# A change to a kernel

A Trainium2 kernel in raw Bass. Each change is traced through the code before it is run; then its result is given, and at the end why.

## The inputs

From the reference program:

~~~python
kernel_name = 'mk_decoder_preln_d2_seqx_r8_765c23'
~~~

The reference program's inputs, by name, type and shape:

~~~text
x: float32 [16, 64, 128]
ctx_1024: float32 [16, 64, 128]
fside_BxSx4_0: float32 [16, 64, 4]
L0_attn_Wr: float32 [1024, 128]
L0_attn_br: float32 [1024]
L0_attn_Wk: float32 [1024, 128]
L0_attn_bk: float32 [1024]
L0_attn_Wv: float32 [1024, 128]
L0_attn_bv: float32 [1024]
L0_attn_Wo: float32 [128, 1024]
L0_attn_bo: float32 [128]
L0_attn_time_decay: float32 [1024]
L0_attn_U: float32 [1024]
L0_xattn_Wq: float32 [1024, 128]
L0_xattn_bq: float32 [1024]
L0_xattn_Wk: float32 [1024, 128]
L0_xattn_bk: float32 [1024]
L0_xattn_Wv: float32 [1024, 128]
L0_xattn_bv: float32 [1024]
L0_xattn_Wo: float32 [128, 1024]
L0_xattn_bo: float32 [128]
L0_xattn_Wg: float32 [16, 8]
L0_xattn_bg: float32 [16]
L0_ffn_w_gate: float32 [384, 128]
L0_ffn_w_up: float32 [384, 128]
L0_ffn_w_down: float32 [128, 384]
L1_attn_W_qkv: float32 [128, 384]
L1_attn_b_qkv: float32 [384]
L1_xattn_Wq: float32 [128, 16, 8]
L1_xattn_Wk: float32 [128, 16, 8]
L1_xattn_Wv: float32 [128, 16, 8]
L1_xattn_Wo: float32 [16, 8, 128]
L1_ffn_rhs: float32 [128, 128]
~~~

## The kernel

This version passes the check below. Parts that the changes do not touch are left out, as marked.

~~~python
import math
from contextlib import ExitStack
import numpy as np
import concourse.bass as bass
from concourse import mybir
F32 = mybir.dt.float32
BF16 = mybir.dt.bfloat16
ALU = mybir.AluOpType
ACT = mybir.ActivationFunctionType
AX = mybir.AxisListType
P = 128
B, S, D = 16, 64, 128
TOK = B * S
HALF = TOK // 2
TILES = TOK // P
H = 16
NCH = 8
HID = 3
BLK = 32
LN_EPS = 1e-5
MAGIC = 12582912.0
QMAX16 = 32767.0
TWO_PI_HI = 6.28125
TWO_PI_LO = 2.0 * math.pi - 6.28125
PI_IN = 3.1415925
CONST_COLS = dict(ident=128, mean=128, t_rem=64, scan_mask=512, head_mask=8, half_mask=2, q_delta=16, pick=135, j_mask=8, phase=1,
                  turn=1)
PAR_COLS = dict(br=8, bk=8, bv=8, td=8, u=8, bo=1, xbq=8, xbk=8, xbv=8, xbo=1, bg=2, wg=16, abq=1, abk=1, abv=16,
                box_n=256)
def offsets(cols):
    at, found = 0, {}
    for name, n in cols.items():
        found[name] = (at, at + n)
        at += n
    return found, at
CONST_AT, CONST_N = offsets(CONST_COLS)
PAR_AT, PAR_N = offsets(PAR_COLS)
class Semaphores:
    pass
def build_program(nc, xT, ctxT, boxes, rkvo, par_in, const_in, xw_in, ffn_in, l1_in, out, g_scratch):
    with ExitStack() as ctx:
        def sb(name, shape, dt=F32):
            return ctx.enter_context(nc.sbuf_tensor(name, shape, dt))
        def sem(name):
            return ctx.enter_context(nc.semaphore(name))
        pA, pB, pC, pD = (ctx.enter_context(nc.psum_tensor(n, [P, 1024], F32)) for n in ("pA", "pB", "pC", "pD"))
        x = sb("x", [P, TOK])
        xn = sb("xn", [P, TOK])
# ... lines 49 to 54 left out
        ffn_w = sb("ffn_w", [P, 9 * P])
# ... lines 56 to 59 left out
        small = sb("small", [P, 256])
        arena_a = sb("arena_a", [P, 18752])
        arena_b = sb("arena_b", [P, 13000])
        def c(name):
            a, b = CONST_AT[name]
            return const[:, a:b]
        def p(name, i=None, n=1):
            a, b = PAR_AT[name]
            return par[:, a:b] if i is None else par[:, bass.ds(a + i, n)]
        ident, mean_w = c("ident"), c("mean")
        def carver(arena):
            at = [0]
            def carve(n):
                at[0] += n
                assert at[0] <= arena.shape[1], at[0]
                return arena[:, at[0] - n:at[0]]
            return carve
# ... lines 77 to 102 left out
        pt_x = [ca(1024).rearrange("p (c t) -> p c t", c=NCH) for _ in range(2)]
        on_x = [ca(1024) for _ in range(2)]
        ot_x = [ca(1024).rearrange("p (c t) -> p c t", c=NCH) for _ in range(2)]
        cf = carver(arena_b)
        gate = cf(HID * TOK)
        up = cf(HID * TOK)
        sig = cf(HID * TOK)
        fx = cf(TOK)
        wq_t = cf(9 * P)
        ffn_wT = cf(9 * P)
        wq_s = cf(36)
        wq_r = cf(36)
        cl = carver(arena_b)
        xb1 = [cl(P) for _ in range(2)]
        q1 = [cl(2 * P).rearrange("p (b g n) -> p b g n", b=2, g=2) for _ in range(2)]
        km1 = [cl(8 * P).rearrange("p (h t) -> p h t", h=8) for _ in range(2)]
        v1 = [[cl(H * 9).rearrange("p (c s d) -> p c s d", c=8, s=2) for _ in range(2)] for _ in range(2)]
        s1 = [cl(1024) for _ in range(2)]
        pt1 = [cl(1024).rearrange("p (c t) -> p c t", c=8) for _ in range(2)]
        on1 = [cl(P) for _ in range(2)]
        om1 = [cl(1024).rearrange("p (d j h) -> p d j h", d=8, j=8) for _ in range(2)]
        ot1 = [cl(P) for _ in range(2)]
        cq = carver(arena_a)
        xt = cq(TOK)
        xct = cq(TOK)
# ... lines 128 to 143 left out
        s.ffn_in = sem("ffn_in")
# ... lines 145 to 157 left out
        s.dve_step = sem("dve_step")
# ... lines 159 to 177 left out
        s.ln_rstd = sem("ln_rstd")
        s.ln_done = sem("ln_done")
# ... lines 180 to 213 left out
        s.s_done = sem("s_done")
        s.t_psum = sem("t_psum")
        s.pt_done = sem("pt_done")
        s.o_psum = sem("o_psum")
        s.o_inv = sem("o_inv")
        s.on_done = sem("on_done")
        s.to_psum = sem("to_psum")
        s.ot_done = sem("ot_done")
        s.wo_psum = sem("wo_psum")
        s.x2_done = sem("x2_done")
        s.ones_set = sem("ones_set")
        s.f_amax = sem("f_amax")
        s.f_tr = sem("f_tr")
        s.f_gmax = sem("f_gmax")
        s.f_bc = sem("f_bc")
        s.f_rec = sem("f_rec")
        s.f_q1 = sem("f_q1")
        s.f_q3 = sem("f_q3")
        s.w_q = sem("w_q")
        s.w_tr = sem("w_tr")
        s.w_done = sem("w_done")
        s.h_psum = sem("h_psum")
        s.h_done = sem("h_done")
        s.h_sig = sem("h_sig")
        s.h_o = sem("h_o")
        s.x3_done = sem("x3_done")
        s.xb_done = sem("xb_done")
        s.a_qk = sem("a_qk")
        s.a_q = sem("a_q")
        s.a_kd = sem("a_kd")
        s.a_vp = sem("a_vp")
# ... lines 245 to 283 left out
        def half(t, h):
            return t[:, h * HALF:(h + 1) * HALF]
        def heads(t, n=H):
            return t.rearrange("p (h k) -> p h k", h=n)
        def cols(t, n):
            return t.unsqueeze(2).to_broadcast([t.shape[0], t.shape[1], n])
        def rows(t, n):
            return t.unsqueeze(1).to_broadcast([t.shape[0], n, t.shape[1]])
        def o_place(cc):
            return (pD, 130 * cc) if cc < 3 else (pD, 512 + 130 * (cc - 3)) if cc < 6 else (pB, 512 + 130 * (cc - 6))
        block = ctx.enter_context(nc.Block())
        def run_steps(eng, step):
            step(0, 0, True, True, False, False)
            step(1, 1, True, True, True, False)
            with eng.Fori(2, TILES - 3, 2) as t:
                step(t, 0, True, True, True, True)
                step(t + 1, 1, True, True, True, True)
            step(TILES - 2, 0, True, True, True, True)
            step(TILES - 1, 1, False, True, True, True)
            step(TILES, 0, False, False, True, True)
            step(TILES + 1, 1, False, False, False, True)
        def run_tiles(eng, step):
            step(0, 0, False, True)
            with eng.Fori(1, TILES - 2, 2) as t:
                step(t, 1, True, True)
                step(t + 1, 0, True, True)
            step(TILES - 1, 1, True, False)
        def run_chunks(eng, step):
            for n in range(4):
                step(n, n // 2, n % 2, n // 2 % 2, True, n > 0, n)
            with eng.Fori(2, NCH - 1, 2) as ch:
                for j in range(4):
                    step(2 * ch + j, ch + j // 2, j % 2, j // 2 % 2, True, True, 99)
            step(2 * NCH, NCH, 0, 0, False, True, 99)
# ... lines 318 to 360 left out
        def _(pe):
            def mm(o, l, r, start=True, stop=True, **kw):
                return nc.tensor.matmul(o, l, r, start=start, stop=stop, **kw)
            def layer_norm(n, ready):
                ready()
                for h in range(2):
                    mm(half(pA, h), mean_w, half(x, h)).then_inc(s.ln_mean, 1)
                for h in range(2):
                    pe.wait_ge(s.ln_sq, 2 * n + h + 1)
                    mm(half(pB, h), mean_w, half(sq, h)).then_inc(s.ln_var, 1)
            def ready0():
                pe.wait_ge(s.x_in, 32)
                pe.wait_ge(s.const_in, 16)
# ... lines 374 to 410 left out
            pe.wait_ge(s.y_done, 2 * NCH)
            mm(half(pD, 1), w_o[1], y_sb[1], start=False, stop=False, skip_group_check=True).then_inc(s.o_acc, 1)
            layer_norm(1, lambda: pe.wait_ge(s.x1_done, 2))
            pe.wait_ge(s.xw_in, 16)
            wq, wk, wv, wo = (xw[:, 1024 * i:1024 * (i + 1)] for i in range(4))
# ... lines 416 to 418 left out
            pe.wait_ge(s.bo2_done, 1)
            pe.wait_ge(s.ln_done, 4)
            def x_q(t):
                for cc in range(NCH):
                    last = mm(pA[:, cc * P:(cc + 1) * P], wq[:, cc * P:(cc + 1) * P], xn[:, bass.ds(t * P, P)])
                last.then_inc(s.q_psum, 1)
            def x_k(t, u):
                pe.wait_ge(ctx_in[u], 8 * t + 16 - 8 * u)
                for cc in range(NCH):
                    last = mm(pC[:, cc * P:(cc + 1) * P], wk[:, cc * P:(cc + 1) * P], ctx_b[u])
                last.then_inc(s.kx_psum, 1)
            def x_v(t, u):
                pe.wait_ge(s.kx_done, 2 * t + 2)
                for sl in range(2):
                    last = mm(half(pC, sl), ctx_b[u], wv[:, 512 * sl:512 * sl + 512])
                last.then_inc(s.vx_psum, 1)
            def x_out_transposed(t, u):
                pe.wait_ge(s.on_done, t + 1)
                for cc in range(NCH):
                    last = nc.tensor.transpose(pB[:, cc * P:(cc + 1) * P], on_x[u][:, cc * P:(cc + 1) * P], ident)
                last.then_inc(s.to_psum, 1)
            def x_wo(t, u):
                pe.wait_ge(s.ot_done, t + 1)
                for cc in range(NCH):
                    last = mm(pD[:, 0:P], wo[:, cc * P:(cc + 1) * P], ot_x[u][:, cc, :], start=cc == 0, stop=cc == NCH - 1)
                last.then_inc(s.wo_psum, 1)
            def xattn(t, u, prev, nxt):
# ... lines 446 to 472 left out
                if prev:
                    pe.wait_ge(s.x2_done, t)
                for b in range(2):
                    for cc in range(NCH):
                        bank, at = o_place(cc)
                        last = mm(bank[64 * b:64 * b + 64, at:at + 130], pt_x[u][:, cc, 64 * b:64 * b + 64],
                                  v_bd[u][b][:, cc, :, :])
                last.then_inc(s.o_psum, 1)
            x_q(0)
            x_k(0, 0)
            x_v(0, 0)
            run_tiles(pe, xattn)
            x_out_transposed(TILES - 1, 1)
            x_wo(TILES - 1, 1)
            layer_norm(2, lambda: pe.wait_ge(s.x2_done, TILES))
            pe.wait_ge(s.w_q, 1)
            for j in range(9):
                dst = (pC, pD)[j // 8][:, (j % 8) * P:(j % 8 + 1) * P]
                last = nc.tensor.transpose(dst, wq_t[:, j * P:(j + 1) * P], ident)
            last.then_inc(s.w_tr, 1)
            def spread_max(n):
                pe.wait_ge(s.f_amax, n + 1)
                nc.tensor.transpose(pD[0:1, 512:640], small[:, 0:1], ident).then_inc(s.f_tr, 1)
                pe.wait_ge(s.f_gmax, n + 1)
                mm(pD[:, 640:641], ones_row, small[0:1, 1:2]).then_inc(s.f_bc, 1)
            ones_row = c("mean")[0:1, :]
            spread_max(0)
            pe.wait_ge(s.f_q3, 1)
            pe.wait_ge(s.w_done, 1)
            banks = [half(pA, 0), half(pA, 1), half(pB, 0), half(pB, 1), half(pC, 0), half(pC, 1)]
            for k in range(2):
                for j in range(2 * HID):
                    if k:
                        pe.wait_ge(s.h_done, j + 1)
                    mm(banks[j], ffn_wT[:, (k * HID + j // 2) * P:(k * HID + j // 2 + 1) * P],
                       half(fx, j % 2)).then_inc(s.h_psum, 1)
            for n in range(1, 5):
                spread_max(n)
            pe.wait_ge(s.h_o, 1)
            for h in range(2):
                for j in range(HID):
                    last = mm(half(pA, h), ffn_wT[:, (6 + j) * P:(7 + j) * P],
                              gate[:, j * TOK + h * HALF:j * TOK + (h + 1) * HALF], start=j == 0, stop=j == HID - 1)
                last.then_inc(s.h_psum, 1)
            def attention(base, cross):
                wq1, wk1, wv1 = ((l1w[:, (3 * cross + i) * P:(3 * cross + i + 1) * P]) for i in range(3))
                def project(t, u, first):
                    n = base + t
                    if cross:
                        pe.wait_ge(ctx1_in[u], 8 * t + 16 - 8 * u)
                    else:
                        pe.wait_ge(s.xb_done, t + 1)
                    if not first:
# ... lines 526 to 528 left out
                    mm(pC[:, 512:640], wq1, xn[:, bass.ds(t * P, P)])
                    mm(pC[:, 640:768], wk1, xb1[u]).then_inc(s.a_qk, 1)
                    mm(pC[:, 0:P], xb1[u], wv1).then_inc(s.a_vp, 1)
                def step(t, u, nxt, now, prev, prev2):
                    v, n = 1 - u, base + t
# ... lines 534 to 542 left out
                    if prev2 and cross:
                        pe.wait_ge(s.a_on, n - 1)
                        if not static or t >= 3:
                            pe.wait_ge(s.a_x, n - 2)
                        nc.tensor.transpose(pD[:, 0:P], on1[u], ident).then_inc(s.a_to, 1)
                    if prev:
                        pe.wait_ge(s.a_pt, 2 * n)
# ... lines 550 to 560 left out
                    if prev2 and cross:
                        pe.wait_ge(s.a_ot, t - 1)
                        mm(pD[:, P:2 * P], l1w[:, 6 * P:7 * P], ot1[u]).then_inc(s.a_wo, 1)
                    if prev2 and not cross:
                        pe.wait_ge(s.a_om, n - 1)
# ... lines 566 to 581 left out
            pe.wait_ge(s.l1_in, 16)
            layer_norm(3, lambda: pe.wait_ge(s.x3_done, 2))
            pe.wait_ge(s.ln_done, 8)
            step, project = attention(0, 0)
            project(0, 0, True)
            run_steps(pe, step)
            layer_norm(4, lambda: pe.wait_ge(s.a_x, TILES))
            pe.wait_ge(s.ln_done, 10)
            step, project = attention(TILES, 1)
            project(0, 0, False)
# ... lines 592 to 618 left out
        def _(act):
            def layer_norm(n):
                for h in range(2):
                    act.wait_ge(s.ln_xc, 2 * n + h + 1)
                    nc.scalar.activation(half(sq, h), half(xc, h), ACT.Square).then_inc(s.ln_sq, 1)
                for h in range(2):
                    act.wait_ge(s.ln_var, 2 * n + h + 1)
                    nc.scalar.activation(half(sq, h), half(pB, h), ACT.Ln, bias=eps[:]).then_inc(s.ln_ln, 1)
                    act.wait_ge(s.ln_ln, 2 * n + h + 1)
                    nc.scalar.activation(half(sq, h), half(sq, h), ACT.Exp, scale=-0.5).then_inc(s.ln_rstd, 1)
            TABLES = "natural_log_exp_and_others"
# ... lines 630 to 632 left out
            def side(t, h):
                return t[:, 2048 * h:2048 * h + 2048]
# ... lines 635 to 637 left out
            for h in range(2):
# ... lines 639 to 644 left out
                nc.scalar.activation(side(turns, h), side(feat, h), ACT.Identity, scale=100.0 / (2 * math.pi),
                                     bias=c("turn")).then_inc(s.box_t, 1)
            for h in range(2):
                act.wait_ge(s.box_cl, h + 1)
# ... lines 649 to 651 left out
            def rwkv(n, ch, h, u, front, back, n_static):
                if front:
# ... lines 654 to 656 left out
                    if n_static >= 2:
                        act.wait_ge(s.sume_done, n - 1)
                    nc.scalar.activation(e_sh[h][:, 1:HALF + 1], z_sb[h], ACT.Exp, bias=p("bk", ch)).then_inc(s.e_done, 1)
                    act.wait_ge(s.par_set, 3)
                    act.wait_ge(s.k_psum, n1)
# ... lines 662 to 666 left out
                if back:
                    act.wait_ge(s.d_done, n)
                    nc.scalar.activation(er[1 - h], er[1 - h], ACT.Ln).then_inc(s.d_log, 1)
                    act.wait_ge(s.d_log, n)
                    nc.scalar.activation(er[1 - h], er[1 - h], ACT.Exp, scale=-1.0).then_inc(s.d_inv, 1)
                if front:
                    act.wait_ge(s.par_set, 3)
# ... lines 674 to 692 left out
            def x_values(t, u):
                act.wait_ge(s.vx_psum, t + 1)
                for b in range(2):
                    for sl in range(2):
                        nc.scalar.activation(v_bd[u][b][64 * sl:64 * sl + 64, :, sl, 0:64],
                                             pC[64 * b:64 * b + 64, 512 * sl:512 * sl + 512]
                                             .rearrange("p (c d) -> p c d", c=NCH), ACT.Copy).then_inc(s.vx_done, 1)
            def x_out(t, u):
                act.wait_ge(s.to_psum, t + 1)
                nc.scalar.activation(ot_x[u].rearrange("p c t -> p (c t)"), pB[:, :], ACT.Copy).then_inc(s.ot_done, 1)
            def xattn(t, u, prev, nxt):
                if prev:
                    x_out(t - 1, 1 - u)
                act.wait_ge(s.t_psum, t + 1)
                nc.scalar.activation(pt_x[u].rearrange("p c t -> p (c t)"), pB[:, :], ACT.Exp).then_inc(s.pt_done, 1)
                if nxt:
                    if prev:
                        act.wait_ge(s.o_psum, t)
                    x_values(t + 1, 1 - u)
            x_values(0, 0)
            run_tiles(act, xattn)
            x_out(TILES - 1, 1)
            layer_norm(2)
            act.wait_ge(s.w_tr, 1)
            nc.scalar.activation(ffn_wT[:, 0:1024], pC[:, :], ACT.Copy)
            nc.scalar.activation(ffn_wT[:, 1024:1152], pD[:, 0:P], ACT.Copy).then_inc(s.w_done, 1)
            banks = [half(pA, 0), half(pA, 1), half(pB, 0), half(pB, 1), half(pC, 0), half(pC, 1)]
            for k in range(2):
                for j in range(2 * HID):
                    act.wait_ge(s.h_psum, 2 * HID * k + j + 1)
                    nc.scalar.activation((gate, up)[k][:, j * HALF:(j + 1) * HALF], banks[j], ACT.Copy)\
                        .then_inc(s.h_done, 1)
            act.wait_ge(s.f_rec, 2)
            nc.scalar.activation(gate, gate, ACT.Identity, scale=small[:, 12:13], bias=small[:, 8:9]).then_inc(s.f_q1, 1)
            act.wait_ge(s.f_q3, 2)
            nc.scalar.activation(sig, gate, ACT.Sigmoid, scale=small[:, 10:11]).then_inc(s.h_sig, 1)
            nc.scalar.preload_act_table_set(TABLES)
            act.wait_ge(s.f_rec, 3)
            nc.scalar.activation(up, up, ACT.Identity, scale=small[:, 22:23], bias=small[:, 8:9]).then_inc(s.f_q1, 1)
            act.wait_ge(s.f_rec, 4)
            nc.scalar.activation(gate, gate, ACT.Identity, scale=small[:, 32:33], bias=small[:, 8:9]).then_inc(s.f_q1, 1)
            act.wait_ge(s.f_rec, 5)
            nc.scalar.activation(gate, gate, ACT.Identity, scale=small[:, 42:43], bias=small[:, 8:9]).then_inc(s.f_q1, 1)
            def attention(base, cross):
                def values(t, u, static_n):
                    n = base + t
                    act.wait_ge(s.a_ones, 12)
                    act.wait_ge(s.a_vp, n + 1)
                    if static_n is None or static_n >= 2:
                        act.wait_ge(s.a_o, n - 1)
                    for b in range(2):
                        for sl in range(2):
                            nc.scalar.activation(v1[u][b][64 * sl:64 * sl + 64, :, sl, 0:8],
                                                 pC[64 * b:64 * b + 64, 0:P].rearrange("p (c s d) -> p c s d", c=8, s=2)
                                                 [:, :, sl, :], ACT.Copy).then_inc(s.a_v, 1)
                def step(t, u, nxt, now, prev, prev2):
                    v, n = 1 - u, base + t
                    if prev2 and cross:
                        act.wait_ge(s.a_to, n - 1)
                        nc.scalar.activation(ot1[u], pD[:, 0:P], ACT.Copy).then_inc(s.a_ot, 1)
                    if nxt:
                        values(t + 1, v, base + t + 1 if isinstance(t, int) else None)
                    if now:
                        for b in range(2):
                            act.wait_ge(s.a_tp, 2 * n + 1 + b)
                            nc.scalar.activation(pt1[u][:, 4 * b:4 * b + 4, :].rearrange("p c t -> p (c t)"), half(pB, b),
                                                 ACT.Exp).then_inc(s.a_pt, 1)
                return step, values
# ... lines 761 to 768 left out
            for h in range(2):
                act.wait_ge(s.t_x, h + 1)
                nc.scalar.activation(half(xt, h), half(pA, h), ACT.Copy).then_inc(s.t_xs, 1)
            for h in range(2):
                act.wait_ge(s.t_xc, h + 1)
                nc.scalar.activation(half(sqt, h), half(xct, h), ACT.Square).then_inc(s.t_sq, 1)
                act.wait_ge(s.t_ss, h + 1)
                st = small[:, 128 + 8 * h:132 + 8 * h]
                nc.scalar.activation(st, st, ACT.Ln, bias=eps[:], scale=1.0 / D).then_inc(s.t_ln, 1)
                act.wait_ge(s.t_ln, h + 1)
                nc.scalar.activation(st, st, ACT.Exp, scale=-0.5).then_inc(s.t_rs, 1)
            for h in range(2):
                act.wait_ge(s.t_qT, h + 1)
                nc.scalar.activation(half(q8T, h), half(pB, h).bitcast(BF16)[:, 0:HALF], ACT.Copy).then_inc(s.t_qTs, 1)
        @block.gpsimd
        def _(pool):
            g = nc.gpsimd
            g.memset(eps[:], LN_EPS)
            g.memset(small[:, 8:9], MAGIC).then_inc(s.consts_set, 1)
            g.memset(xnp[:, :, 0:1], 0.0)
            g.memset(xnp[:, :, S + 1:S + 2], 0.0)
# ... lines 790 to 795 left out
            n_wh = small_n[64:128, 0:64].rearrange("p (b o) -> p b o", b=B).unsqueeze(3).to_broadcast([64, B, 4, S])
            pool.wait_ge(s.consts_set, 2)
            pool.wait_ge(s.box_a, 1)
            pool.wait_ge(s.box_b, 1)
            g.tensor_tensor(f4[64:128], m_wh, n_wh, ALU.mult).then_inc(s.box_wh, 1)
            def rwkv(n, ch, h, u, front, back, n_static):
                if not front:
                    return
                pool.wait_ge(s.eu_clip, n + 1)
                pool.wait_ge(s.sume_done, n + 1)
                g.tensor_tensor(sum_e[h], sum_e[h], eu[h], ALU.add).then_inc(s.b_done, 1)
                pool.wait_ge(s.euv_done, n + 1)
                pool.wait_ge(s.sumev_done, n + 1)
                g.tensor_tensor(sum_ev[h], sum_ev[h], euv[h], ALU.add).then_inc(s.a_done, 1)
            run_chunks(pool, rwkv)
            pool.wait_ge(s.g_out, 16 * 16)
            for u in range(2):
                g.memset(k_bd[u].rearrange("p c s t -> p (c s t)"), 0.0).then_inc(s.ones_set, 1)
                for b in range(2):
                    g.memset(v_bd[u][b].rearrange("p c s d -> p (c s d)"), 0.0).then_inc(s.ones_set, 1)
            pool.wait_ge(s.ones_set, 6)
            for u in range(2):
                for b in range(2):
                    for sl in range(2):
                        g.memset(v_bd[u][b][64 * sl:64 * sl + 64, :, sl, 64:65], 1.0).then_inc(s.bd_zero, 1)
            pool.wait_ge(s.bd_zero, 8)
            pool.wait_ge(s.x3_done, 2)
            for u in range(2):
                for b in range(2):
                    g.memset(v1[u][b].rearrange("p c s d -> p (c s d)"), 0.0).then_inc(s.a_ones, 1)
            pool.wait_ge(s.a_ones, 4)
            for u in range(2):
                for b in range(2):
                    for sl in range(2):
                        g.memset(v1[u][b][64 * sl:64 * sl + 64, :, sl, 8:9], 1.0).then_inc(s.a_ones, 1)
            pool.wait_ge(s.a_ones, 12)
            def copy_tile(t, u, static):
                if not static or t >= 2:
                    pool.wait_ge(s.a_vp, t - 1)
                g.tensor_copy(xb1[u], xn[:, bass.ds(t * P, P)]).then_inc(s.xb_done, 1)
            def step(t, u, nxt, now, prev, prev2):
                if nxt:
                    copy_tile(t + 1, 1 - u, isinstance(t, int))
                if prev:
                    pool.wait_ge(s.a_on, t)
                    if not isinstance(t, int) or t >= 3:
                        pool.wait_ge(s.a_to, t - 2)
                    g.tensor_tensor(om1[1 - u], on1[1 - u].rearrange("p (h d) -> p d h", d=8).unsqueeze(2)
                                    .to_broadcast([P, 8, 8, H]),
                                    c("j_mask").unsqueeze(1).unsqueeze(3).to_broadcast([P, 8, 8, H]), ALU.mult)\
                        .then_inc(s.a_om, 1)
            pool.wait_ge(s.ln_done, 8)
            copy_tile(0, 0, True)
            run_steps(pool, step)
        @block.vector
        def _(dve):
            v_ = nc.vector
            linked = [0]
            def link(ins):
                linked[0] += 1
                ins.then_inc(s.dve_step, 1)
                dve.wait_ge(s.dve_step, linked[0])
            def layer_norm(n, out_of):
                for h in range(2):
                    dve.wait_ge(s.ln_mean, 2 * n + h + 1)
                    v_.tensor_tensor(half(xc, h), half(x, h), half(pA, h), ALU.subtract).then_inc(s.ln_xc, 1)
                for h in range(2):
                    dve.wait_ge(s.ln_rstd, 2 * n + h + 1)
                    o, split = out_of(h)
                    a, b = half(xc, h), half(sq, h)
                    if split:
                        a, b = (t.rearrange("p (b s) -> p b s", s=S) for t in (a, b))
                    v_.tensor_tensor(o, a, b, ALU.mult).then_inc(s.ln_done, 1)
            dve.wait_ge(s.x_in, 32)
            dve.wait_ge(s.consts_set, 2)
# ... lines 871 to 873 left out
            for h in range(2):
                dve.wait_ge(s.ln_done, h + 1)
                prev = xnp[:, 8 * h:8 * h + 8, 0:S]
                nxt = xnp[:, 8 * h:8 * h + 8, 2:S + 2]
# ... lines 878 to 913 left out
            def side(t, h):
                return t[:, 2048 * h:2048 * h + 2048]
# ... lines 916 to 941 left out
            def rwkv(n, ch, h, u, front, back, n_static):
# ... lines 943 to 956 left out
                if front:
# ... lines 958 to 969 left out
                    dve.wait_ge(s.eu_done, n + 1)
                    v_.tensor_scalar(eu[h], eu[h], math.exp(-20.0), math.exp(10.0), ALU.max, ALU.min).then_inc(s.eu_clip, 1)
                    dve.wait_ge(s.eu_clip, n + 1)
                    v_.scalar_tensor_tensor(euv[h], half(pB, h), p("bv", ch), eu[h], ALU.add, ALU.mult)\
# ... lines 974 to 983 left out
            for h in range(2):
                dve.wait_ge(s.o_acc, 2 * NCH)
                v_.tensor_scalar(half(x, h), half(pD, h), p("bo"), None, ALU.add).then_inc(s.x1_done, 1)
            dve.wait_ge(s.x1_done, 2)
            layer_norm(1, lambda h: (half(xn, h), False))
            dve.wait_ge(s.bo2_psum, 1)
            v_.tensor_scalar(der[:, 24:25], pD[:, 512:513], p("xbo"), None, ALU.add).then_inc(s.bo2_done, 1)
            dve.wait_ge(s.bo2_done, 1)
            dve.wait_ge(s.g_in, 16)
            def x_queries(t, u):
                dve.wait_ge(s.q_psum, t + 1)
                for k in range(2):
                    v_.tensor_tensor(q_x[u][:, 4 * k:4 * k + 4, :], half(pA, k).rearrange("p (c t) -> p c t", c=4),
                                     cols(p("xbq")[:, 4 * k:4 * k + 4], P), ALU.add).then_inc(s.q_done, 1)
            def x_keys(t, u):
                dve.wait_ge(s.kx_psum, t + 1)
                for sl in range(2):
                    r = slice(64 * sl, 64 * sl + 64)
                    v_.tensor_tensor(k_bd[u][r, :, sl, :], pC[r, :].rearrange("p (c t) -> p c t", c=NCH),
                                     cols(p("xbk"), P)[r], ALU.add).then_inc(s.kx_done, 1)
            def x_norm(t, u):
                dve.wait_ge(s.o_psum, t + 1)
                inv = small[:, 64:80]
                groups = ((pD, 0, 0, 3), (pD, 512, 3, 3), (pB, 512, 6, 2))
                for bank, at, c0, k in groups:
                    o = bank[:, at:at + 130 * k].rearrange("p (h d) -> p h d", d=65)
                    last = v_.reciprocal(inv[:, 2 * c0:2 * (c0 + k)].unsqueeze(2), o[:, :, 64:65])
                last.then_inc(s.o_inv, 1)
                dve.wait_ge(s.o_inv, t + 1)
                for bank, at, c0, k in groups:
                    o = bank[:, at:at + 130 * k].rearrange("p (h d) -> p h d", d=65)
                    last = v_.tensor_tensor(heads(on_x[u])[:, 2 * c0:2 * (c0 + k), :], o[:, :, 0:64],
                                            cols(inv[:, 2 * c0:2 * (c0 + k)], 64), ALU.mult)
                last.then_inc(s.on_done, 1)
            def x_residual(t):
                dve.wait_ge(s.wo_psum, t + 1)
                xs = x[:, bass.ds(t * P, P)]
                v_.scalar_tensor_tensor(xs, pD[:, 0:P], der[:, 24:25], xs, ALU.add, ALU.add).then_inc(s.x2_done, 1)
            def xattn(t, u, prev, nxt):
                if prev:
# ... lines 1024 to 1029 left out
                mx = small[:, 80:96]
                v_.tensor_reduce(mx, heads(s_x[u]), axis=AX.X, op=ALU.max).then_inc(s.s_max, 1)
                dve.wait_ge(s.s_max, t + 1)
                v_.tensor_tensor(heads(s_x[u]), heads(s_x[u]), cols(mx, S), ALU.subtract).then_inc(s.s_done, 1)
                if nxt:
                    x_keys(t + 1, 1 - u)
                if prev:
                    x_residual(t - 1)
                if nxt:
                    x_queries(t + 1, 1 - u)
            dve.wait_ge(s.bd_zero, 8)
            x_queries(0, 0)
            x_keys(0, 0)
            run_tiles(dve, xattn)
            x_norm(TILES - 1, 1)
            x_residual(TILES - 1)
            dve.wait_ge(s.ffn_in, 16)
            w3 = ffn_w[:].rearrange("p (k i) -> p k i", i=BLK)
            link(v_.tensor_reduce(wq_s, w3, axis=AX.X, op=ALU.max, apply_absolute_value=True))
            link(v_.tensor_scalar(wq_s, wq_s, 1.0 / 7.0, 1e-12, ALU.mult, ALU.max))
            link(v_.reciprocal(wq_r, wq_s))
            t3 = wq_t.rearrange("p (k i) -> p k i", i=BLK)
            link(v_.tensor_tensor(t3, w3, cols(wq_r, BLK), ALU.mult))
            link(v_.tensor_scalar(wq_t, wq_t, MAGIC, MAGIC, ALU.add, ALU.subtract))
            link(v_.tensor_scalar(wq_t, wq_t, 7.0, -8.0, ALU.min, ALU.max))
            v_.tensor_tensor(t3, t3, cols(wq_s, BLK), ALU.mult).then_inc(s.w_q, 1)
            dve.wait_ge(s.x2_done, TILES)
            layer_norm(2, lambda h: (half(xn, h), False))
            def amax(src, n):
                v_.tensor_reduce(small[:, 0:1], src, axis=AX.X, op=ALU.max, apply_absolute_value=True)\
                    .then_inc(s.f_amax, 1)
            def scale_of(n, factor, base):
                dve.wait_ge(s.f_tr, n + 1)
                v_.tensor_reduce(small[0:1, 1:2], pD[0:1, 512:640], axis=AX.X, op=ALU.max).then_inc(s.f_gmax, 1)
                dve.wait_ge(s.f_bc, n + 1)
                if factor is None:
                    link(v_.tensor_scalar(small[:, base:base + 1], pD[:, 640:641], 128.0, 1.0 / QMAX16, ALU.mult, ALU.mult))
                else:
                    link(v_.tensor_scalar(small[:, base:base + 1], pD[:, 640:641], 128.0 / QMAX16, factor, ALU.mult, ALU.mult))
                link(v_.tensor_scalar(small[:, base:base + 1], small[:, base:base + 1], 1e-12, None, ALU.max))
                link(v_.reciprocal(small[:, base + 1:base + 2], small[:, base:base + 1]))
                v_.tensor_scalar(small[:, base + 2:base + 3], small[:, base + 1:base + 2],
                                 1.0 if factor is None else factor, None, ALU.mult).then_inc(s.f_rec, 1)
                dve.wait_ge(s.f_rec, n + 1)
            def clip(dst, n):
                link(v_.tensor_scalar(dst, dst, MAGIC, QMAX16, ALU.subtract, ALU.min))
                v_.tensor_scalar(dst, dst, -QMAX16 - 1.0, None, ALU.max).then_inc(s.f_q3, 1)
            dve.wait_ge(s.ln_done, 6)
            amax(xn[:], 0)
            scale_of(0, None, 0 + 4)
            link(v_.tensor_scalar(fx, xn[:], small[:, 6:7], MAGIC, ALU.mult, ALU.add))
            clip(fx, 0)
            dve.wait_ge(s.h_done, 2 * HID)
            amax(gate, 1)
            scale_of(1, small[:, 4:5], 10)
            dve.wait_ge(s.f_q1, 1)
            clip(gate, 1)
            dve.wait_ge(s.f_q3, 2)
            dve.wait_ge(s.h_done, 4 * HID)
            amax(up, 2)
            scale_of(2, small[:, 4:5], 20)
            dve.wait_ge(s.h_sig, 1)
            link(v_.tensor_scalar(sig, sig, 65536.0, MAGIC, ALU.mult, ALU.add))
            link(v_.tensor_scalar(sig, sig, MAGIC, 65535.0, ALU.subtract, ALU.min))
            link(v_.tensor_scalar(sig, sig, 0.0, 1.0 / 65536.0, ALU.max, ALU.mult))
            link(v_.tensor_tensor(gate, gate, sig, ALU.mult))
            amax(gate, 3)
            scale_of(3, small[:, 10:11], 30)
            dve.wait_ge(s.f_q1, 2)
            clip(up, 2)
            dve.wait_ge(s.f_q1, 3)
            clip(gate, 3)
            dve.wait_ge(s.f_q3, 4)
            link(v_.tensor_scalar(small[:, 50:51], small[:, 30:31], small[:, 20:21], None, ALU.mult))
            link(v_.tensor_tensor(gate, gate, up, ALU.mult))
            amax(gate, 4)
            scale_of(4, small[:, 50:51], 40)
            dve.wait_ge(s.f_q1, 4)
            clip(gate, 4)
            dve.wait_ge(s.f_q3, 5)
            v_.tensor_scalar(gate, gate, small[:, 40:41], None, ALU.mult).then_inc(s.h_o, 1)
            for h in range(2):
                dve.wait_ge(s.h_psum, 4 * HID + h + 1)
                v_.tensor_tensor(half(x, h), half(x, h), half(pA, h), ALU.add).then_inc(s.x3_done, 1)
            dve.wait_ge(s.x3_done, 2)
            def attention(base, cross):
                def queries_keys(t, u):
                    n = base + t
                    dve.wait_ge(s.a_qk, n + 1)
                    q = pC[:, 512:640].rearrange("p (b n) -> p b n", b=2)
                    k = rows(pC[:, 640:768], 8)
                    for gg in range(2):
                        mask = c("half_mask")[:, gg:gg + 1]
                        if cross:
                            v_.tensor_scalar(q1[u][:, :, gg, :], q, 8.0 ** -0.5, mask, ALU.mult, ALU.mult).then_inc(s.a_q, 1)
                        else:
                            v_.tensor_scalar(q1[u][:, :, gg, :], q, p("abq"), mask, ALU.add, ALU.mult).then_inc(s.a_q, 1)
                    masks = cols(c("head_mask"), P)
                    if cross:
                        v_.tensor_tensor(km1[u], k, masks, ALU.mult).then_inc(s.a_kd, 1)
                    else:
                        v_.scalar_tensor_tensor(km1[u], k, p("abk"), masks, ALU.add, ALU.mult).then_inc(s.a_kd, 1)
                def step(t, u, nxt, now, prev, prev2):
                    v, n = 1 - u, base + t
                    if now:
                        for b in range(2):
                            mx = small[:, 112 + 8 * b:120 + 8 * b]
                            dve.wait_ge(s.a_s, 2 * n + 1 + b)
                            v_.tensor_reduce(mx, heads(half(pA, b), 8), axis=AX.X, op=ALU.max).then_inc(s.a_max, 1)
                            dve.wait_ge(s.a_max, 2 * n + 1 + b)
                            v_.tensor_tensor(heads(half(s1[u], b), 8), heads(half(pA, b), 8), cols(mx, S), ALU.subtract)\
                                .then_inc(s.a_sd, 1)
                    if nxt:
                        queries_keys(t + 1, v)
                    if prev:
                        dve.wait_ge(s.a_o, n)
                        if not isinstance(t, int) or t >= 3:
                            dve.wait_ge(s.a_to, n - 2) if cross else dve.wait_ge(s.a_om, n - 2)
                        o = pD[:, 512:512 + 9 * H].rearrange("p (h d) -> p h d", d=9)
                        inv = small[:, 96:112]
                        v_.reciprocal(inv.unsqueeze(2), o[:, :, 8:9]).then_inc(s.a_oinv, 1)
                        dve.wait_ge(s.a_oinv, n)
                        v_.tensor_tensor(on1[v].rearrange("p (h d) -> p h d", h=H), o[:, :, 0:8], cols(inv, 8),
                                         ALU.mult).then_inc(s.a_on, 1)
                    if prev2:
                        xs = x[:, bass.ds((t - 2) * P, P)]
                        if cross:
                            dve.wait_ge(s.a_wo, t - 1)
                            v_.tensor_tensor(xs, xs, pD[:, P:2 * P], ALU.add).then_inc(s.a_x, 1)
                        else:
                            dve.wait_ge(s.a_to, n - 1)
                            xs = xs.rearrange("p (b h o) -> p b o h", b=2, h=H)
                            v_.tensor_tensor(xs, xs, pD[:, 0:P].rearrange("p (b o h) -> p b o h", b=2, o=4),
                                             ALU.add).then_inc(s.a_x, 1)
                return step, queries_keys
# ... lines 1165 to 1169 left out
            run_steps(dve, step)
            dve.wait_ge(s.a_x, TILES)
            layer_norm(4, lambda h: (half(xn, h), False))
            step, queries_keys = attention(TILES, 1)
# ... lines 1174 to 1182 left out
            link(v_.tensor_scalar(rT, rT, small[:, 161:162], MAGIC, ALU.mult, ALU.add))
            v_.tensor_scalar(r_diag, ident, small[:, 162:163], None, ALU.mult).then_inc(s.r_dg, 1)
            link(v_.tensor_scalar(rT, rT, MAGIC, 127.0, ALU.subtract, ALU.min))
            v_.tensor_scalar(r8T[:], rT, -127.0, None, ALU.max).then_inc(s.r_q, 1)
            dve.wait_ge(s.r_qs, 1)
            dve.wait_ge(s.r_row_p, 1)
            v_.tensor_copy(r8[:], pC[:, 128:192].bitcast(BF16))
            v_.tensor_copy(r_row, pC[:, 256:384]).then_inc(s.r_row_s, 1)
            def tiles4(t, h):
                return half(t, h).rearrange("p (t d) -> p t d", d=D)
# ... lines 1193 to 1219 left out
def constants():
    q = np.arange(P)
    found = dict(
        ident=np.eye(P),
        mean=np.full((P, P), 1.0 / D),
        t_rem=np.tile(S - 1.0 - np.arange(S), (P, 1)),
        scan_mask=np.tile(np.arange(HALF) % S != 0, (P, 1)),
# ... lines 1227 to 1235 left out
def kernel(**inputs):
# ... lines 1237 to 1239 left out
    def chunked(v):
        return v.reshape(-1, P).T
# ... lines 1242 to 1247 left out
    par = dict(
# ... lines 1249 to 1255 left out
        abv=np.tile(a["L1_attn_b_qkv"][2 * P:].reshape(H, 8).T, (16, 1)),
        box_n=np.tile(boxes.reshape(B, 4, 16, 4).transpose(2, 0, 1, 3).reshape(16, 256), (8, 1)),
# ... lines 1258 to 1272 left out
    args = [nc.dram_tensor(k, v.shape, F32, kind="ExternalInput").ap() for k, v in arrays.items()]
    out = nc.dram_tensor("out", (TOK, D), F32, kind="ExternalOutput").ap()
    g_scratch = nc.dram_tensor("g_scratch", (TOK, 1024), F32, kind="Internal").ap()
# ... lines 1276 to 1279 left out
~~~

## The check

Each version is built for the chip and then run in the instruction-level simulator with its race detector on. The run must end, and the outputs must be finite and agree with the reference within bounds. A version can fail by a data race, a semaphore race, a deadlock, NaN or inf, wrong values, a read of memory that it has not written, or a refusal by the build. The simulator fills memory that was never written with NaN and refuses most reads of bytes that still belong to an earlier tile.

## Change 1, to the kernel above

~~~diff
--- before.py
+++ after.py
@@ -112,6 +112,7 @@
         ffn_wT = cf(9 * P)
         wq_s = cf(36)
         wq_r = cf(36)
+        f_diag = cf(P)
         cl = carver(arena_b)
         xb1 = [cl(P) for _ in range(2)]
         q1 = [cl(2 * P).rearrange("p (b g n) -> p b g n", b=2, g=2) for _ in range(2)]
@@ -223,12 +224,15 @@
         s.x2_done = sem("x2_done")
         s.ones_set = sem("ones_set")
         s.f_amax = sem("f_amax")
-        s.f_tr = sem("f_tr")
-        s.f_gmax = sem("f_gmax")
+        s.f_part = sem("f_part")
         s.f_bc = sem("f_bc")
         s.f_rec = sem("f_rec")
         s.f_q1 = sem("f_q1")
         s.f_q3 = sem("f_q3")
+        s.w_s = sem("w_s")
+        s.w_n = sem("w_n")
+        s.w_r = sem("w_r")
+        s.w_c = sem("w_c")
         s.w_q = sem("w_q")
         s.w_tr = sem("w_tr")
         s.w_done = sem("w_done")
@@ -482,23 +486,22 @@
             x_k(0, 0)
             x_v(0, 0)
             run_tiles(pe, xattn)
+            pe.wait_ge(s.w_q, 1)
+            for j in range(9):
+                last = nc.tensor.transpose(pC[:, j * P:(j + 1) * P] if j < 8 else pA[:, 0:P],
+                                           wq_t[:, j * P:(j + 1) * P], ident)
+            last.then_inc(s.w_tr, 1)
             x_out_transposed(TILES - 1, 1)
             x_wo(TILES - 1, 1)
-            layer_norm(2, lambda: pe.wait_ge(s.x2_done, TILES))
-            pe.wait_ge(s.w_q, 1)
-            for j in range(9):
-                dst = (pC, pD)[j // 8][:, (j % 8) * P:(j % 8 + 1) * P]
-                last = nc.tensor.transpose(dst, wq_t[:, j * P:(j + 1) * P], ident)
-            last.then_inc(s.w_tr, 1)
+            def ffn_mean():
+                pe.wait_ge(s.x2_done, TILES)
+                pe.wait_ge(s.w_done, 1)
+            layer_norm(2, ffn_mean)
             def spread_max(n):
                 pe.wait_ge(s.f_amax, n + 1)
-                nc.tensor.transpose(pD[0:1, 512:640], small[:, 0:1], ident).then_inc(s.f_tr, 1)
-                pe.wait_ge(s.f_gmax, n + 1)
-                mm(pD[:, 640:641], ones_row, small[0:1, 1:2]).then_inc(s.f_bc, 1)
-            ones_row = c("mean")[0:1, :]
+                mm(pD[:, 512:640], mean_w, f_diag).then_inc(s.f_bc, 1)
             spread_max(0)
             pe.wait_ge(s.f_q3, 1)
-            pe.wait_ge(s.w_done, 1)
             banks = [half(pA, 0), half(pA, 1), half(pB, 0), half(pB, 1), half(pC, 0), half(pC, 1)]
             for k in range(2):
                 for j in range(2 * HID):
@@ -506,10 +509,12 @@
                         pe.wait_ge(s.h_done, j + 1)
                     mm(banks[j], ffn_wT[:, (k * HID + j // 2) * P:(k * HID + j // 2 + 1) * P],
                        half(fx, j % 2)).then_inc(s.h_psum, 1)
-            for n in range(1, 5):
+                    if k and j == 2:
+                        spread_max(1)
+            for n in range(2, 5):
                 spread_max(n)
-            pe.wait_ge(s.h_o, 1)
-            for h in range(2):
+            for h in range(2):
+                pe.wait_ge(s.h_o, h + 1)
                 for j in range(HID):
                     last = mm(half(pA, h), ffn_wT[:, (6 + j) * P:(7 + j) * P],
                               gate[:, j * TOK + h * HALF:j * TOK + (h + 1) * HALF], start=j == 0, stop=j == HID - 1)
@@ -711,28 +716,23 @@
                     x_values(t + 1, 1 - u)
             x_values(0, 0)
             run_tiles(act, xattn)
+            act.wait_ge(s.w_tr, 1)
+            nc.scalar.activation(ffn_wT[:, 0:1024], pC[:, :], ACT.Copy)
+            nc.scalar.activation(ffn_wT[:, 1024:1152], pA[:, 0:P], ACT.Copy).then_inc(s.w_done, 1)
             x_out(TILES - 1, 1)
             layer_norm(2)
-            act.wait_ge(s.w_tr, 1)
-            nc.scalar.activation(ffn_wT[:, 0:1024], pC[:, :], ACT.Copy)
-            nc.scalar.activation(ffn_wT[:, 1024:1152], pD[:, 0:P], ACT.Copy).then_inc(s.w_done, 1)
+            nc.scalar.preload_act_table_set("sigmoid_and_others")
             banks = [half(pA, 0), half(pA, 1), half(pB, 0), half(pB, 1), half(pC, 0), half(pC, 1)]
             for k in range(2):
                 for j in range(2 * HID):
                     act.wait_ge(s.h_psum, 2 * HID * k + j + 1)
                     nc.scalar.activation((gate, up)[k][:, j * HALF:(j + 1) * HALF], banks[j], ACT.Copy)\
                         .then_inc(s.h_done, 1)
-            act.wait_ge(s.f_rec, 2)
-            nc.scalar.activation(gate, gate, ACT.Identity, scale=small[:, 12:13], bias=small[:, 8:9]).then_inc(s.f_q1, 1)
             act.wait_ge(s.f_q3, 2)
-            nc.scalar.activation(sig, gate, ACT.Sigmoid, scale=small[:, 10:11]).then_inc(s.h_sig, 1)
+            for i in range(2):
+                nc.scalar.activation(sig[:, 1536 * i:1536 * i + 1536], gate[:, 1536 * i:1536 * i + 1536], ACT.Sigmoid,
+                                     scale=small[:, 10:11]).then_inc(s.h_sig, 1)
             nc.scalar.preload_act_table_set(TABLES)
-            act.wait_ge(s.f_rec, 3)
-            nc.scalar.activation(up, up, ACT.Identity, scale=small[:, 22:23], bias=small[:, 8:9]).then_inc(s.f_q1, 1)
-            act.wait_ge(s.f_rec, 4)
-            nc.scalar.activation(gate, gate, ACT.Identity, scale=small[:, 32:33], bias=small[:, 8:9]).then_inc(s.f_q1, 1)
-            act.wait_ge(s.f_rec, 5)
-            nc.scalar.activation(gate, gate, ACT.Identity, scale=small[:, 42:43], bias=small[:, 8:9]).then_inc(s.f_q1, 1)
             def attention(base, cross):
                 def values(t, u, static_n):
                     n = base + t
@@ -819,6 +819,16 @@
                     for sl in range(2):
                         g.memset(v_bd[u][b][64 * sl:64 * sl + 64, :, sl, 64:65], 1.0).then_inc(s.bd_zero, 1)
             pool.wait_ge(s.bd_zero, 8)
+            w3 = ffn_w[:].rearrange("p (k i) -> p k i", i=BLK)
+            t3 = wq_t.rearrange("p (k i) -> p k i", i=BLK)
+            pool.wait_ge(s.w_s, 1)
+            g.tensor_tensor(t3, w3, cols(wq_r, BLK), ALU.mult).then_inc(s.w_n, 1)
+            pool.wait_ge(s.w_n, 1)
+            g.tensor_scalar(wq_t, wq_t, MAGIC, MAGIC, ALU.add, ALU.subtract).then_inc(s.w_r, 1)
+            pool.wait_ge(s.w_r, 1)
+            g.tensor_scalar(wq_t, wq_t, 7.0, -8.0, ALU.min, ALU.max).then_inc(s.w_c, 1)
+            pool.wait_ge(s.w_c, 1)
+            g.tensor_tensor(t3, t3, cols(wq_s, BLK), ALU.mult).then_inc(s.w_q, 1)
             pool.wait_ge(s.x3_done, 2)
             for u in range(2):
                 for b in range(2):
@@ -1040,74 +1050,75 @@
             dve.wait_ge(s.bd_zero, 8)
             x_queries(0, 0)
             x_keys(0, 0)
+            dve.wait_ge(s.ffn_in, 16)
+            link(v_.tensor_reduce(wq_s, ffn_w[:].rearrange("p (k i) -> p k i", i=BLK), axis=AX.X, op=ALU.max,
+                                  apply_absolute_value=True))
+            link(v_.tensor_scalar(wq_s, wq_s, 1.0 / 7.0, 1e-12, ALU.mult, ALU.max))
+            v_.reciprocal(wq_r, wq_s).then_inc(s.w_s, 1)
             run_tiles(dve, xattn)
             x_norm(TILES - 1, 1)
             x_residual(TILES - 1)
-            dve.wait_ge(s.ffn_in, 16)
-            w3 = ffn_w[:].rearrange("p (k i) -> p k i", i=BLK)
-            link(v_.tensor_reduce(wq_s, w3, axis=AX.X, op=ALU.max, apply_absolute_value=True))
-            link(v_.tensor_scalar(wq_s, wq_s, 1.0 / 7.0, 1e-12, ALU.mult, ALU.max))
-            link(v_.reciprocal(wq_r, wq_s))
-            t3 = wq_t.rearrange("p (k i) -> p k i", i=BLK)
-            link(v_.tensor_tensor(t3, w3, cols(wq_r, BLK), ALU.mult))
-            link(v_.tensor_scalar(wq_t, wq_t, MAGIC, MAGIC, ALU.add, ALU.subtract))
-            link(v_.tensor_scalar(wq_t, wq_t, 7.0, -8.0, ALU.min, ALU.max))
-            v_.tensor_tensor(t3, t3, cols(wq_s, BLK), ALU.mult).then_inc(s.w_q, 1)
             dve.wait_ge(s.x2_done, TILES)
             layer_norm(2, lambda h: (half(xn, h), False))
-            def amax(src, n):
-                v_.tensor_reduce(small[:, 0:1], src, axis=AX.X, op=ALU.max, apply_absolute_value=True)\
-                    .then_inc(s.f_amax, 1)
-            def scale_of(n, factor, base):
-                dve.wait_ge(s.f_tr, n + 1)
-                v_.tensor_reduce(small[0:1, 1:2], pD[0:1, 512:640], axis=AX.X, op=ALU.max).then_inc(s.f_gmax, 1)
+            def amax(src, column=0):
+                return v_.tensor_reduce(small[:, column:column + 1], src, axis=AX.X, op=ALU.max, apply_absolute_value=True)
+            def scale_of(n, parts, factor, base):
+                if parts > 1:
+                    link(v_.tensor_reduce(small[:, 0:1], small[:, 0:parts], axis=AX.X, op=ALU.max))
+                v_.tensor_scalar(f_diag, ident, small[:, 0:1], None, ALU.mult).then_inc(s.f_amax, 1)
                 dve.wait_ge(s.f_bc, n + 1)
+                sc, inv, use = (small[:, base + i:base + i + 1] for i in range(3))
+                link(v_.tensor_reduce(inv, pD[:, 512:640], axis=AX.X, op=ALU.max))
                 if factor is None:
-                    link(v_.tensor_scalar(small[:, base:base + 1], pD[:, 640:641], 128.0, 1.0 / QMAX16, ALU.mult, ALU.mult))
+                    link(v_.tensor_scalar(sc, inv, 128.0 / QMAX16, 1e-12, ALU.mult, ALU.max))
+                    v_.reciprocal(use, sc).then_inc(s.f_rec, 1)
                 else:
-                    link(v_.tensor_scalar(small[:, base:base + 1], pD[:, 640:641], 128.0 / QMAX16, factor, ALU.mult, ALU.mult))
-                link(v_.tensor_scalar(small[:, base:base + 1], small[:, base:base + 1], 1e-12, None, ALU.max))
-                link(v_.reciprocal(small[:, base + 1:base + 2], small[:, base:base + 1]))
-                v_.tensor_scalar(small[:, base + 2:base + 3], small[:, base + 1:base + 2],
-                                 1.0 if factor is None else factor, None, ALU.mult).then_inc(s.f_rec, 1)
+                    link(v_.tensor_scalar(sc, inv, 128.0 / QMAX16, factor, ALU.mult, ALU.mult))
+                    link(v_.tensor_scalar(sc, sc, 1e-12, None, ALU.max))
+                    link(v_.reciprocal(inv, sc))
+                    v_.tensor_scalar(use, inv, factor, None, ALU.mult).then_inc(s.f_rec, 1)
                 dve.wait_ge(s.f_rec, n + 1)
-            def clip(dst, n):
-                link(v_.tensor_scalar(dst, dst, MAGIC, QMAX16, ALU.subtract, ALU.min))
-                v_.tensor_scalar(dst, dst, -QMAX16 - 1.0, None, ALU.max).then_inc(s.f_q3, 1)
-            dve.wait_ge(s.ln_done, 6)
-            amax(xn[:], 0)
-            scale_of(0, None, 0 + 4)
-            link(v_.tensor_scalar(fx, xn[:], small[:, 6:7], MAGIC, ALU.mult, ALU.add))
-            clip(fx, 0)
-            dve.wait_ge(s.h_done, 2 * HID)
-            amax(gate, 1)
-            scale_of(1, small[:, 4:5], 10)
-            dve.wait_ge(s.f_q1, 1)
-            clip(gate, 1)
+                return sc, use
+            for h in range(2):
+                dve.wait_ge(s.ln_done, 5 + h)
+                last = amax(half(xn, h), h)
+            link(last)
+            s_x16, use = scale_of(0, 2, None, 14)
+            for h in range(2):
+                link(v_.tensor_scalar(half(fx, h), half(xn, h), use, MAGIC, ALU.mult, ALU.add))
+            v_.tensor_scalar(fx, fx, MAGIC, None, ALU.subtract).then_inc(s.f_q3, 1)
+            def piece_maxima(src, done):
+                for j in range(2 * HID):
+                    dve.wait_ge(s.h_done, done + j + 1)
+                    last = amax(src[:, j * HALF:(j + 1) * HALF], j)
+                link(last)
+            piece_maxima(gate, 0)
+            s_gate, use = scale_of(1, 2 * HID, s_x16, 10)
+            link(v_.tensor_scalar(gate, gate, use, MAGIC, ALU.mult, ALU.add))
+            v_.tensor_scalar(gate, gate, MAGIC, None, ALU.subtract).then_inc(s.f_q3, 1)
+            piece_maxima(up, 2 * HID)
+            s_up, use = scale_of(2, 2 * HID, s_x16, 20)
+            link(v_.tensor_scalar(up, up, use, MAGIC, ALU.mult, ALU.add))
+            link(v_.tensor_scalar(up, up, MAGIC, None, ALU.subtract))
             dve.wait_ge(s.f_q3, 2)
-            dve.wait_ge(s.h_done, 4 * HID)
-            amax(up, 2)
-            scale_of(2, small[:, 4:5], 20)
-            dve.wait_ge(s.h_sig, 1)
-            link(v_.tensor_scalar(sig, sig, 65536.0, MAGIC, ALU.mult, ALU.add))
-            link(v_.tensor_scalar(sig, sig, MAGIC, 65535.0, ALU.subtract, ALU.min))
-            link(v_.tensor_scalar(sig, sig, 0.0, 1.0 / 65536.0, ALU.max, ALU.mult))
-            link(v_.tensor_tensor(gate, gate, sig, ALU.mult))
-            amax(gate, 3)
-            scale_of(3, small[:, 10:11], 30)
-            dve.wait_ge(s.f_q1, 2)
-            clip(up, 2)
-            dve.wait_ge(s.f_q1, 3)
-            clip(gate, 3)
-            dve.wait_ge(s.f_q3, 4)
-            link(v_.tensor_scalar(small[:, 50:51], small[:, 30:31], small[:, 20:21], None, ALU.mult))
-            link(v_.tensor_tensor(gate, gate, up, ALU.mult))
-            amax(gate, 4)
-            scale_of(4, small[:, 50:51], 40)
-            dve.wait_ge(s.f_q1, 4)
-            clip(gate, 4)
-            dve.wait_ge(s.f_q3, 5)
-            v_.tensor_scalar(gate, gate, small[:, 40:41], None, ALU.mult).then_inc(s.h_o, 1)
+            for i in range(2):
+                a, b = (t[:, 1536 * i:1536 * i + 1536] for t in (sig, gate))
+                dve.wait_ge(s.h_sig, i + 1)
+                link(v_.tensor_scalar(a, a, 65536.0, MAGIC, ALU.mult, ALU.add))
+                link(v_.tensor_scalar(a, a, MAGIC, 65535.0, ALU.subtract, ALU.min))
+                link(v_.scalar_tensor_tensor(b, a, 1.0 / 65536.0, b, ALU.mult, ALU.mult))
+                link(amax(b, i))
+            s_gate2, use = scale_of(3, 2, s_gate, 30)
+            link(v_.tensor_scalar(gate, gate, use, MAGIC, ALU.mult, ALU.add))
+            link(v_.tensor_scalar(small[:, 50:51], s_gate2, s_up, None, ALU.mult))
+            link(v_.scalar_tensor_tensor(gate, gate, MAGIC, up, ALU.subtract, ALU.mult))
+            link(amax(gate))
+            s_o, use = scale_of(4, 1, small[:, 50:51], 40)
+            g3 = gate.rearrange("p (j t) -> p j t", j=HID)
+            for h in range(2):
+                o = g3[:, :, h * HALF:(h + 1) * HALF]
+                link(v_.tensor_scalar(o, o, use, MAGIC, ALU.mult, ALU.add))
+                v_.tensor_scalar(o, o, MAGIC, s_o, ALU.subtract, ALU.mult).then_inc(s.h_o, 1)
             for h in range(2):
                 dve.wait_ge(s.h_psum, 4 * HID + h + 1)
                 v_.tensor_tensor(half(x, h), half(x, h), half(pA, h), ALU.add).then_inc(s.x3_done, 1)
~~~

### Trace

1. The diff in order.
- Carves: `f_diag = cf(P)` is added in arena_b.
- Semaphores: `f_tr` and `f_gmax` go; `f_part`, `w_s`, `w_n`, `w_r` and `w_c` come.
- PE: the nine weight transposes move before `x_out_transposed(TILES - 1, 1)`, into pC and pA[:, 0:P]. `spread_max` becomes one matmul of `mean_w` and `f_diag` into pD[:, 512:640]. `spread_max(1)` moves inside the second projection loop. `h_o` is waited on per half.
- ACT: the weight copies move earlier, a sigmoid table preload appears, the Identity roundings go, and the sigmoid is split at 1536 columns.
- Pool: four weight-quantising operations on `wq_t` are added.
- DVE: weight scales move before `run_tiles`; maxima, scales and rounding are rewritten; small columns 0 to 5, 10 to 12, 14 to 16, 20 to 22, 30 to 32, 40 to 42 and 50 are used.

2. Space and overlays. gate, up and sig end at 9216, fx at 10240, wq_t at 11392, ffn_wT at 12544, wq_s at 12580, wq_r at 12616, f_diag at 12744. The limit asserted is 13000 columns, and the arena does not grow. The `cl` carve ends at 256+512+2048+576+2048+2048+256+2048+256 = 10048, so layer 1 does not overlap the weight buffers.

3. Do cross-attention buffers share the wq columns, now that those are written during `run_tiles`? The `ca` carve holds pt_x, on_x, ot_x at 6144 columns. If v_bd, q_x, k_bd and s_x are there too, the shapes add 4160 and 6144, or 16448, which exceeds arena_b's 13000 and fits arena_a's 18752. The `ca` line itself is left out. RWKV users of arena_b precede: DVE has passed `dve.wait_ge(s.bd_zero, 8)`, behind the pool's `g_out` wait, and also `x1_done`.

4. Weight chain. DVE waits `ffn_in` 16, links the reduce and the scaling, then increments `w_s` on the reciprocal. Pool waits `w_s` 1, so ffn_w, wq_s and wq_r are all written. Then `w_n`, `w_r`, `w_c` each go 0 to 1 with a wait between, which covers the warning that Pool instructions are not barriers among cores. All operands are SBUF, legal for GpSimd. `cols`, `MAGIC`, `ffn_w` and `wq_t` are in scope. Values match the old DVE sequence.

5. Could the earlier `ffn_in` wait hang? The DMA's issuing lines are left out. The destination is the dedicated tensor `ffn_w`, so no printed line makes that DMA need the end of cross-attention. This stays an unseen point, not a fault.

6. PE transposes after `run_tiles`. pC's last users are `x_keys(7)` and `x_values(7)`. `x_v` waits `kx_done` 2t+2 = 16. The tile 7 output matmuls consume v_bd, which `x_values(7)` fills from pC; their wait is in left-out lines. pA's last readers are the queries and scores of tile 7; `s_done` follows those on DVE and gates the transposes read by ACT's Exp. The nine destinations are pC 0 to 1023 and pA 0 to 127. DVE's concurrent `x_norm(7)` reads pD and pB, so no bank is shared.

7. Deadlock around this move. PE waits `w_q`; Pool needs only `bd_zero` 8 and `w_s`, both before tile processing. ACT waits `w_tr`, copies, then does `x_out(7)`, which waits `to_psum` 8. PE reaches that after `w_tr` and `on_done` 8 from DVE. The order is acyclic.

8. Reuse of pA and pC. `layer_norm(2, ffn_mean)` waits `x2_done` 8 and `w_done` 1 before writing pA. `w_done` sits on the second ACT copy; the Trainium skill's PSUM page states that ScalarE's queue is strict FIFO, and ACT performs the pC copy first. The removed later `w_done` wait is thus covered by this earlier one, also for reads of ffn_wT and the writes of pC at projection banks 4 and 5.

9. `spread_max`. `f_diag` is ident times the per-partition maximum. Multiplying by mean gives max[n]/128 in every row, and the reduce then `128.0 / QMAX16` restores the scale. pD bank 1 was last read by `x_norm(7)`, before DVE's f_amax. For n = 0 to 4, DVE writes f_diag, f_amax becomes n+1, PE writes pD, f_bc becomes n+1, DVE reads under a link. The next f_diag write follows on DVE after f_bc, so PE has finished reading. `small[:, 0:1]` is overwritten only afterwards.

10. Small columns. Two or six maxima are gathered in columns 0 to 5; column 8 keeps MAGIC untouched. Is an unlinked earlier maximum seen? `link(last)` waits on the last reduce in a FIFO engine, so earlier ones precede it, with that completion as the intervening wait. The in-place reduction to column 0 has a single output after the inputs. Bases 14, 10, 20, 30 and 40 use three columns each and do not collide.

11. Projection loop. k = 0: h_psum goes 1 to 6, ACT raises h_done to 6. k = 1, j = 0, 1, 2: PE waits h_done 1, 2, 3 and h_psum reaches 9. Then `spread_max(1)` waits f_amax 2, which DVE issues after h_done 6; ACT needs only h_psum 6. PE then does j = 3, 4, 5 to h_psum 12. DVE waits h_done 7 to 12 for `up`, so no cycle exists. Rounds 2, 3, 4 follow in DVE order.

12. Does removal of the ACT roundings lose an order? DVE now rounds gate itself under links and raises `f_q3` to 2. ACT waits 2 and reads gate and column 10, already written. DVE touches gate columns 0 to 1535 only after h_sig 1, and 1536 to 3071 after h_sig 2. Each sig half is written before its wait. Nothing waits on `f_q1`, `f_tr` or `f_gmax` in printed lines any more; `f_part` is unused.

13. Numbers. The missing clips to -32768 and 32767 are safe since each scale comes from the maximum itself; rounding could reach 32767 with negligible excess. Sigmoid is non-negative, so the missing max with 0 is harmless, and the min 65535 remains. `(gate - MAGIC) * up` finishes the rounding of `gate` after `scale_of(3, ...)`. Column 50 is s_gate2 times s_up as before. The final line multiplies by s_o. An ACT fused rounding becomes DVE multiply then add, possibly one step apart on rare ties.

14. Output. For h = 0, g3[:, :, 0:512] covers j*1024 to j*1024+511, exactly what PE reads after h_o 1; DVE works on h = 1 columns then. PE writes pA bank 0, later bank 1 while DVE reads bank 0 after h_psum 13. h_psum 14 closes half 1.

15. Tables. Ln and Exp of `layer_norm(2)` precede the sigmoid preload; the ACT page lists copy as filler in every set, and TABLES is restored before the later Exp.

16. The riskiest new access is the early transpose into pC and pA[:, 0:P]; the tile 7 dependencies and `ffn_mean`'s `pe.wait_ge(s.w_done, 1)` bound it. The residual doubts are the left-out ffn DMA position and tile waits. The forecast is a pass.

Verdict before the run: it passes the check (chance of passing: 82 in 100).

### Result

The version passed the check.

## Why change 1 passed

A near version failed with a data race:

~~~text
RaceCondition: Single-core race (core 0)
READ(xn) without proper synchronization with prior op WRITE(xn) which is DVE instruction #359, but this READ is only synchronized with DVE instructions through #358.
Prior Instruction I-2844 : DVE TensorTensor wait:S[ln_rstd]>=5 out=[dt.float32@xn_set:[[1024, 128], [1, 512]]] in=[dt.float32@xc_set:[[1024, 128], [1, 512]], dt.float32@sq_set:[[1024, 128], [1, 512]]] op=AluOpType.mult  update:S[ln_done]++1
Current Instruction I-2847 : DVE TensorReduce out=[dt.float32@small_set:[[256, 128], [1, 1]]] in=[dt.float32@xn_set:[[1024, 128], [1, 1024]]] op=AluOpType.max axis=AxisListType.X apply_absolute_value=True  update:S[dve_step]++1
~~~

From that version to this one:

~~~diff
--- before.py
+++ after.py
@@ -1080,6 +1080,9 @@
                 dve.wait_ge(s.f_rec, n + 1)
                 return sc, use
-            link(amax(xn[:]))
-            s_x16, use = scale_of(0, 1, None, 4)
+            for h in range(2):
+                dve.wait_ge(s.ln_done, 5 + h)
+                last = amax(half(xn, h), h)
+            link(last)
+            s_x16, use = scale_of(0, 2, None, 14)
             for h in range(2):
                 link(v_.tensor_scalar(half(fx, h), half(xn, h), use, MAGIC, ALU.mult, ALU.add))
~~~

The easiest place to break is the first read of the new `xn` by the maxima. The change deletes `dve.wait_ge(s.ln_done, 6)`, and `layer_norm(2, ...)` and the reduce run on the same engine. Program order is not enough: the Trainium skill's VectorE page says the DRAIN does not make a same-engine read-after-write safe, and the message applies the same rule.

`dve.wait_ge(s.ln_done, 5 + h)` keeps it right. Layer norms 0 and 1 leave `ln_done` at 4, so the halves of norm 2 raise it to 5 and 6, and each `amax(half(xn, h), h)` waits for its own half.

The near version has `link(amax(xn[:]))` with no such wait. Its message names I-2844, whose `ln_rstd` wait of 5 marks half 0, against I-2847, the reduce over 1024 columns. I-2847 was synchronized with DVE only through #358, and the write is #359.

The same hunk moves the base from 4 to 14. With base 4, `s_x16` would sit in column 4, which `piece_maxima` overwrites through columns 0 to 5, before `scale_of(1, ...)` uses it as `factor`. The near version has that base as well, but its message reports only the race, so that effect is not shown.

On a chip. No chip run of this version is shown, and a pass in the simulator leaves that open.

The trace in hindsight. The forecast was right. One count in step 3 is false: `x_keys` writes `k_bd[u][r, :, sl, :]` as 8 chunks of 128 tokens for each of two `sl`, so each `k_bd` buffer has 2048 columns, and q_x, k_bd and s_x take 8192, not 6144. The sum is 18496, which still exceeds 13000 and fits 18752, so the step's conclusion stands. The trace is also incomplete: no step tests the removal of `dve.wait_ge(s.ln_done, 6)` or its replacement `5 + h`, the place where the near version failed. Step 10 did check the columns, including base 14 beside maxima in 0 to 5. Step 16 ranked the early transpose as riskiest; steps 6 to 8 bound it by `w_done` and the tile waits.

Step 3 guessed the arena from shapes, and steps 5 and 6 rested on left-out lines for the `ffn_in` DMA and the tile 7 waits. The pass settles those doubts for the simulator, as it does step 13's rounding difference within the check's bounds.

To carry over. When a change splits a Vector reduction and deletes a wait before it, recount the semaphore value each new piece needs, even if the writer is the same engine. Also check that scratch columns for the pieces miss any scale still in use.
